# Feed-forward, causal multi-head attention and second feed-forward over 4096 tokens

A Trainium2 kernel in raw Bass, and a series of changes to it. Each change is traced through the code, then its result is given.

The kernel runs a feed-forward half, causal attention with 16 heads of width 16, and a second feed-forward half over 4096 tokens in tiles of 512. PE does the matmuls and transposes into eight PSUM banks, ACT the GELU, the exponentials and copies, DVE the statistics, residuals and row maxima, Pool the biases and masks, and SP most of the DMA, with semaphore counts as the only ordering between engines. The first 92 row-maximum items (`MX_AHEAD`) of head 0 run beside the first feed-forward half. Attention then walks 2304 units in groups of three, with PE's maxima 92 items ahead of the scores. DVE reduces each maximum into `MXP`, and `split_step` turns finished rows into a softmax shift that SP loads back through `load_m`.

## The inputs

The reference program's inputs, by name, type and shape:

~~~text
L0_attn_x: float32 [1, 4096, 256]
L0_attn_WQ: float32 [16, 16, 256]
L0_attn_WK: float32 [16, 16, 256]
L0_attn_WV: float32 [16, 16, 256]
L0_attn_WO: float32 [16, 256, 16]
L0_ffn_W_exp: float32 [256, 1024]
L0_ffn_b_exp: float32 [1024]
L0_ffn_up_weights: float32 [10, 512, 2, 2]
L0_ffn_up_bias: float32 [1024]
L0_ffn_down_weights: float32 [10, 512, 2, 2]
L0_ffn_W_con: float32 [1024, 256]
L0_ffn_b_con: float32 [256]
L0_ffn_down_bias: float32 [256]
~~~

## The kernel

This version passes the check below. Parts that the changes do not touch are left out, as marked.

~~~python
import concourse.bass as bass
from concourse import mybir
from contextlib import ExitStack
f32 = mybir.dt.float32
f32r = mybir.dt.float32r
i32 = mybir.dt.int32
bf16 = mybir.dt.bfloat16
ALU = mybir.AluOpType
ACT = mybir.ActivationFunctionType
AX = mybir.AxisListType
S, D, H, DH = 4096, 256, 16, 16
HID, STAGES = 1024, 10
P = 128
TILE = 512
NT = S // TILE
NB = S // P
BT = TILE // P
DK = D // P
HB = HID // P
INNER = 7
DV = DH + 1
PARTS = 2
GROUPS = 3
NEXT = 64
SC = GROUPS * DH
SM = SC + PARTS
EPS = 1e-5
RSQRT_BITS = 0x5F3759DF
ORDER = [5, 4, 3, 2, 1, 0, 6, 7]
RANK = {j: ORDER.index(j) for j in ORDER}
CH = [(j, c) for j in ORDER for c in range(j, -1, -1)]
NCH = len(CH)
LAST = {j: max(n for n, (a, _) in enumerate(CH) if a == j) for j in range(NT)}
NMX = NCH * BT
AHEAD = 23
UNITS = [(j, c, k) for j, c in CH for k in range(BT)]
NU = len(UNITS)
UNIT_N = H * NU
GROUP = 3
GROUP_N = UNIT_N // GROUP + 1
VALUES_BEHIND = 3
S_BANKS = 3
P_BUFFERS = 8
K_FIRST = {c: min(n for n, (_, a) in enumerate(CH) if a == c) for c in range(NT)}
FIRST_ROWS = 4
MX0 = [[(CH.index((j, c)), qs) for c in range(j, -1, -1) for qs in range(BT) if CH.index((j, c)) < AHEAD]
       for j in range(NT)]
MX0_START = [sum(len(m) for m in MX0[:j]) for j in range(NT)]
H_AHEAD = 6
MX0_FIRST = (BT - 1) * BT
LAST_LEFT = len(MX0[NT - 2]) - 4
SLICE = 2 * 16
WO_AT, XT_AT = (24, 25, 26, 28), 37
O_BUFFERS = 3
Q32 = 32
MAX_BANKS = (4, 5, 7, 3)
O_BANK = 6
def w_offset(s):
    return 2 * HB * (2 ** s - 1)
def place(j):
    return (j + 2) % NT
W_LEN = w_offset(INNER)
MU_ORDER = (0, 2, 1, 3)
def program(nc, x, w_exp_t, up_w, outer, down_w, w_con, b_con, down_b, wq, wk, wv, wo, out):
    ctx = ExitStack()
    with ctx:
        def sb(name, shape, dt=f32):
            return ctx.enter_context(nc.sbuf_tensor(name, shape, dt))
        def sem(name):
            return ctx.enter_context(nc.semaphore(name))
        X = sb("X", [P, NB, D])
        OA = sb("OA", [P, NB, D])
        V = sb("V", [P, NB, H, DV])
        KT = sb("KT", [P, S])
        QT = sb("QT", [P, S])
        PG = sb("PG", [P, HB, TILE])
        PB = [PG[:, i, :] for i in range(P_BUFFERS)]
        VH = sb("VH", [P, NB, DV])
        MU, MUL = sb("MU", [P, DK, HID]), sb("MUL", [P, DK, HID])
        MD = sb("MD", [P, HB, D])
        WQ, WK, WO = (sb(n, [P, DK, D]) for n in ("WQ", "WK", "WO"))
        XN = sb("XN", [P, BT, D])
        XTH, XTL = (sb(n, [P, DK, TILE]) for n in ("XTH", "XTL"))
# ... lines 84 to 86 left out
        WH, WL = W2[:, 0, :, :, :], W2[:, 1, :, :, :]
        G = PG
# ... lines 89 to 92 left out
        OS = [OS3[:, i, :] for i in range(O_BUFFERS)]
        MASK = sb("MASK", [P, TILE + 3 * P], bf16)
        ident = sb("ident", [P, P])
        SQRT_FIRST = sb("SQRT_FIRST", [P, 1])
        EXP_FIRST = sb("EXP_FIRST", [P, 1])
        OUTER = sb("OUTER", [P, 2 * 48 + HB])
        DU, DD = (OUTER[:, 48 * i:48 * (i + 1)].rearrange("p (s g e) -> p s g e", s=3, g=4) for i in range(2))
        UB = OUTER[:, 96:96 + HB]
        GB = sb("GB", [P, HB])
        OB = sb("OB", [P, D])
        OB2 = OS3[:, 0:D // P, :].rearrange("p a b -> p (a b)")
        BNS = sb("BNS", [P, NB, 6])
        LN = sb("LN", [P, 4, NB])
        MEAN = sb("MEAN", [P, NB])
        RSTD = sb("RSTD", [P, NB])
        MXP = sb("MXP", [P, NB, NT])
        NEGM = sb("NEGM", [P, NB // 2])
        MP = sb("MP", [P, 2, PARTS, NB // 2])
        MT = [sb(f"MT{i}", [P, Q32]) for i in range(2)]
        PS = ctx.enter_context(nc.psum_tensor("PS", [P, 8 * 512], f32))
        def bank(b, n=512):
            return PS[:, b * 512:b * 512 + n]
        def tr_bank(seq):
            return 4 if seq == seq_f2(0) else 0
        def y_bank(b, y=None):
            return bank((4 if y == Y_W0 else 6) + b % 2, D)
        TURNS = []
# ... lines 120 to 122 left out
        def turn_bank(kind, i):
            return 2 + TURNS.index((kind, i)) % 2
        def before_in_bank(kind, i):
            n = TURNS.index((kind, i))
            return TURNS[n - 2] if n >= 2 else None
        GH, GL = (t[:, :].rearrange("p (b t) -> p b t", b=HB) for t in (KT, QT))
        MDH = W2[:, :, :, :, :].rearrange("p a w k d -> p (a w k d)")[:, 0:HB * D].rearrange("p (b d) -> p b d", b=HB)
        MDL = X2[:, :, :, :].rearrange("p a k t -> p (a k t)").rearrange("p (b d) -> p b d", b=HB)
        CK, CQ, NK, NQ = KT[0:NEXT, :], QT[0:NEXT, :], KT[NEXT:P, :], QT[NEXT:P, :]
        oa = OA[:, :, :].rearrange("p a b -> p (a b)")
        vv = V[:, :, :, :].rearrange("p a b c -> p (a b c)")
        g_ = G[:, :, :].rearrange("p a b -> p (a b)")
        def wide(i):
            return oa[:, i * DK * TILE:(i + 1) * DK * TILE].rearrange("p (k t) -> p k t", k=DK)
        OT, SUMS, XT2B = [wide(i) for i in range(2)], [wide(2 + i) for i in range(2)], wide(4)
        def fold_scratch(t):
            w, a = t[:, 0:W_LEN], FOLD_A
            return dict(w=w, a=[t[:, a:a + HID], t[:, a + HID:a + 2 * HID]])
        FOLD_A = 2 * HB * (D + 1)
        FU, FD = fold_scratch(oa), fold_scratch(vv)
        V_TAIL = NB * H * DV - DK * D
        WV = vv[:, V_TAIL:V_TAIL + DK * D].rearrange("p (k d) -> p k d", k=DK)
        BW = D + 1
        WE = g_[:, 0:HB * BW].rearrange("p (b d) -> p b d", b=HB)
        WC = MD
        T0 = oa[:, 0:HB * BW].rearrange("p (b d) -> p b d", b=HB)
        T1 = oa[:, HB * BW:2 * HB * BW].rearrange("p (b d) -> p b d", b=HB)
        TT = oa[:, FOLD_A + HID:FOLD_A + HID + HB * BW].rearrange("p (b d) -> p b d", b=HB)
        AT = oa[:, FOLD_A:FOLD_A + HID]
        def wc_block(b):
            return WC[:, b, :]
        o_parts = nc.dram_tensor("o_parts", [H, Q32, S], f32).ap()
        scratch = {n: nc.dram_tensor(f"{n}_parts", [PARTS, H * DH, S], f32).ap() for n in "qk"}
# ... lines 156 to 175 left out
        v_ps, v_ev = sem("v_ps"), sem("v_ev")
        att_init = sem("att_init")
        ld_ck, ld_cq, ld_nk, ld_nq = ([sem(f"ld_{n}{t}") for t in range(NT)] for n in ("ck", "cq", "nk", "nq"))
        m_ld = [sem("m_ld0"), sem("m_ld1")]
        m_ld_n = [sem("m_ld_n0"), sem("m_ld_n1")]
        st_ps, exp_done, masked, pv_done = sem("st_ps"), sem("exp_done"), sem("masked"), sem("pv_done")
        vh_rdy = [sem(f"vh_rdy{t}") for t in range(NT)]
        mx_ps, mx_red, m_step, mt_ev = (sem(n) for n in ("mx_ps", "mx_red", "m_step", "mt_ev"))
        os_ev, out_done = sem("os_ev"), sem("out_done")
        mdh_rdy, mdl_rdy, gl_rdy = sem("mdh_rdy"), sem("mdl_rdy"), sem("gl_rdy")
        passed = [sem(f"passed_{e}") for e in ("pool", "dve", "pe", "sp")]
        FREE_Y, FREE_H, FREE_QK, FREE_V, FREE_MX = 2, 4, 4, 2, 2
        def seq_f(t):
            return 2 * t - 1 if t else 0
        def seq_p(t):
            return 2 * t + 2 if t < NT - 1 else 2 * NT - 1
        def seq_f2(k):
            return 2 * NT + k
        def tile_at(k):
            return ORDER[k]
        def y_w(t):
            return NT + 2 * t - 1
        def y_f2(t):
            return NT + 2 * t + 2
        Y_W0, Y_LAST = NT, 3 * NT - 1
        def mx0_beside(t):
            late = [(t - 2, i) for i in range(MX0_FIRST, len(MX0[t - 2]))] if t >= 2 else []
            soon = [(t - 1, i) for i in range(min(MX0_FIRST, len(MX0[t - 1])))] if 1 <= t < NT else []
            if t == NT - 1:
                soon = soon[:LAST_LEFT]
            if t == NT:
                late = [(NT - 2, i) for i in range(LAST_LEFT, len(MX0[NT - 2]))]
            return [late[i:i + 2] for i in range(0, len(late), 2)], soon
        def pair(late, place):
            k = ("h5", "qk", "h7", "v").index(place)
            return late[k] if k < len(late) else []
        def beside_y(late, soon, t, b):
            left = [item for p in late[3 if t == NT - 1 else 4:] for item in p] if t < NT else []
            return (left[BT:] + soon)[BT * (b - 1):BT * b] if b else left[0:BT]
        x_v = x.rearrange("(t b p) d -> t p b d", p=P, b=BT)
        def tile_blocks(t):
            return slice(t * BT, (t + 1) * BT)
        def block_at(t, b):
            return slice(t * BT + b, t * BT + b + 1)
        def inner_landed(s):
            return 16 * (1 if 2 ** s < 32 else P // 2 ** s)
# ... lines 222 to 232 left out
        A_FINAL = (INNER - 1) % 2
# ... lines 234 to 243 left out
        def mix_src(down, k, b):
            if k == 0:
                return wc_block(b) if down else bank(b, BW)
            w = D if down else BW
            return (T0, T1)[k % 2][:, b, 0:w]
        def mix_dst(down, k, b):
            w = D if down else BW
            return (T1, T0)[k % 2][:, b, 0:w]
        O_SUM = bank(O_BANK, P)
        MX_AHEAD = AHEAD * BT
        MX_UNITS = UNIT_N - MX_AHEAD
        def unit(u):
            h, i = divmod(u, NU)
            return h, i // BT, *UNITS[i]
        def group_units(g):
            return range(GROUP * g, min(GROUP * (g + 1), UNIT_N))
        def ends_tile(u):
            _, _, _, c, k = unit(u)
            return c == 0 and k == BT - 1
# ... lines 263 to 267 left out
            first = stop
        def tile_ended(n):
            h, n = divmod(n, NCH)
            return [(h, j) for j in range(NT) if 0 <= h < H and LAST[j] == n]
        def max_item(u):
            return u + MX_AHEAD
        def split_items(i):
            h, grp = divmod(i, 2)
            first, last = (LAST[ORDER[FIRST_ROWS - 1]] + 1) * BT if grp else 0, NU if grp else (
                LAST[ORDER[FIRST_ROWS - 1]] + 1) * BT
            return [h * NU + m - MX_AHEAD for m in range(first, last) if h * NU + m >= MX_AHEAD]
        def split_group(i):
            return split_items(i)[-1] // GROUP + 1
        def splits_in(g):
            return [(i, k) for i in range(1, 2 * H) for k in range(4) if split_group(i) + k // GROUP == g]
        def mx_bank(u):
            return MAX_BANKS[u % len(MAX_BANKS)]
        def inner_weights(eng, src, dst, s, sig):
            n = 2 ** s
            rows = src[s].rearrange("a e -> (a e)").rearrange("(g x) -> g x", x=HB * 2 * n)
            w = dst[:, w_offset(s):w_offset(s + 1)]
            if n < 32:
                eng.dma_start(w, rows.unsqueeze(1).to_broadcast([P // n, n, HB * 2 * n])).then_inc(sig, 16)
            else:
                for g in range(P // n):
                    eng.dma_start(w[g * n:(g + 1) * n], rows[g:g + 1].to_broadcast([n, HB * 2 * n])).then_inc(sig, 16)
        block = ctx.enter_context(nc.Block())
        @block.sync
        def _(sp):
# ... lines 297 to 312 left out
            def load_k(kt, h, c, sig):
                ts, hs = slice(c * TILE, (c + 1) * TILE), slice(h * DH, (h + 1) * DH)
                sp.dma_start(kt[0:2 * DH, ts], scratch["k"][0:2, hs, ts]).then_inc(sig, 16)
                sp.dma_start(kt[2 * DH:3 * DH, ts], scratch["k"][0:1, hs, ts]).then_inc(sig, 16)
            def load_q(qt, h, j, sig):
                ts, hs = slice(j * TILE, (j + 1) * TILE), slice(h * DH, (h + 1) * DH)
                to = slice(place(j) * TILE, (place(j) + 1) * TILE)
                sp.dma_start(qt[0:2 * DH, to], scratch["q"][0:1, hs, ts].to_broadcast([2, DH, TILE])).then_inc(sig, 16)
                sp.dma_start(qt[2 * DH:3 * DH, to], scratch["q"][1:2, hs, ts]).then_inc(sig, 16)
            def load_m(i):
# ... lines 323 to 330 left out
            def store_sums(h, j):
                q = h * NT + RANK[j]
                sp.wait_ge(os_ev, q + 1)
                sp.dma_start(o_parts[h, :, j * TILE:(j + 1) * TILE].rearrange("v (b t) -> b v t", b=BT),
                             OS[q % O_BUFFERS][:, :]).then_inc(os_out[q % O_BUFFERS], 16)
# ... lines 336 to 347 left out
            for t in range(NT):
                for w in range(4):
                    sp.wait_ge(parts_done, t * 4 + w + 1 + FREE_QK)
                    dst = scratch["q" if w < 2 else "k"][:, (w % 2) * P:(w % 2 + 1) * P, t * TILE:(t + 1) * TILE]
                    sp.dma_start(dst.rearrange("a p t -> p a t"), SP3[w][:, :, :]
                                 ).then_inc(parts_out[w], 16)
                    if w == 1:
                        if t == NT - 1:
                            load_m(0)
                        sp.wait_ge(parts_out[0], 16 * (t + 2))
                        load_q(NQ, 0, t, ld_nq[t])
                        load_q(CQ, 0, t, ld_cq[t])
                if t == 0:
                    sp.wait_ge(att_init, 1)
                sp.wait_ge(parts_out[2], 16 * (t + 2))
                load_k(NK, 0, t, ld_nk[t])
                load_k(CK, 0, t, ld_ck[t])
            for w in (1, 3):
                sp.wait_ge(parts_out[w], 16 * (NT + 1))
            def split_slot(i):
                return (split_group(i) + 2) * GROUP // BT - 2
            for s in range(-AHEAD, H * NCH + 3):
                for i in range(1, 2 * H):
                    if split_slot(i) == s - 1:
                        load_m(i)
                h, n = divmod(s + AHEAD, NCH)
                j, c = CH[n] if h < H - 1 else (0, 1)
                if j == NT - 1 or c == 0:
                    sp.wait_ge(mx_ps, max(h * NMX + BT * (n + 1), AHEAD * BT))
                    sp.sem_inc(passed[3], 1)
                    if j == NT - 1:
# ... lines 379 to 407 left out
        def _(pool):
            seq = [0]
            def link(ins):
                seq[0] += 1
                ins.then_inc(pool_seq, 1)
                pool.wait_ge(pool_seq, seq[0])
            link(nc.gpsimd.memset(ident[:, :], 0.0))
            nc.gpsimd.affine_select(out=ident[:, :], in_=ident[:, :], compare_op=ALU.not_equal, fill=1.0, base=0,
                                    pattern=[[-1, P]], channel_multiplier=1).then_inc(const_rdy, 1)
            link(nc.gpsimd.memset(MASK[:, :], 0.0))
            nc.gpsimd.affine_select(out=MASK[:, :], in_=MASK[:, :], compare_op=ALU.is_ge, fill=-1e30, base=3 * P,
                                    pattern=[[-1, TILE + 3 * P]], channel_multiplier=1).then_inc(const_rdy, 1)
            pool.wait_ge(const_rdy, 2)
            nc.gpsimd.memset(NK[NEXT // 2:NEXT, :], 1.0)
            nc.gpsimd.memset(CK[NEXT // 2:NEXT, :], 1.0).then_inc(att_init, 1)
            pool.wait_ge(att_init, 1)
            inner_product(nc.gpsimd, FD, link, in_down)
            pool.sem_inc(a_down, 1)
            def add_bias(t, n):
                pool.wait_ge(xn_rdy, n + 1)
                nc.gpsimd.tensor_tensor(X[:, tile_blocks(t), :], X[:, tile_blocks(t), :],
                                        OB[:, :].unsqueeze(1).to_broadcast([P, BT, D]), ALU.add).then_inc(xb_rdy, 1)
            pool.wait_ge(ob_rdy, 1)
            for t in range(NT):
                add_bias(t, seq_f(t))
            def copy_v(h, c):
                if h:
                    pool.wait_ge(pv_done, (h - 1) * NU + (CH.index((NT - 1, c)) + 1) * BT)
                    pool.sem_inc(passed[0], 1)
                nc.gpsimd.tensor_copy(VH[:, c * BT:(c + 1) * BT, :],
                                      V[:, c * BT:(c + 1) * BT, h, :]).then_inc(vh_rdy[c], 1)
            def mask(u):
                _, _, j, c, kb = unit(u)
                if j == c:
                    pool.wait_ge(exp_done, u + 1)
                    pool.sem_inc(passed[0], 1)
                    tri = PB[u % P_BUFFERS][:, kb * P:(kb + 1) * P]
                    nc.gpsimd.affine_select(out=tri, in_=tri, compare_op=ALU.is_ge, fill=0.0, base=0,
                                            pattern=[[1, P]], channel_multiplier=-1).then_inc(masked, 1)
            def copies_v_in(g):
                for u in group_units(g - 2) if g >= 2 else ():
                    h, _, j, c, k = unit(u)
                    if j == NT - 1 and k == BT - 1 and h < H - 1:
                        copy_v(h + 1, c)
            pool.wait_ge(v_ev, NT * BT + FREE_V)
            for c in ORDER:
                copy_v(0, c)
            for g in range(GROUP_N):
                for u in group_units(g):
                    mask(u)
                copies_v_in(g)
            def low_hidden(k):
                for b in range(HB):
                    pool.wait_ge(gelu_done, (k + NT) * HB + b + 1 + FREE_H)
                    nc.gpsimd.tensor_tensor(GL[:, b, :].bitcast(f32r), G[:, b, :], GH[:, b, :], ALU.subtract
                                            ).then_inc(gl_rdy, 1)
            for k in range(NT):
# ... lines 465 to 467 left out
        def _(act):
# ... lines 469 to 472 left out
            nc.scalar.dma_start(OUTER[:, :], outer).then_inc(in_d, 16)
            act.wait_ge(const_rdy, 1)
            nc.scalar.activation(SQRT_FIRST[:, :], ident[:, 0:1], ACT.Sqrt)
            def std(k, cols):
                act.wait_ge(var_rdy, k + 1)
                nc.scalar.activation(LN[:, 3, cols], LN[:, 2, cols], ACT.Sqrt).then_inc(std_rdy, 1)
            def mix_a_side(down, stages, blocks=range(HB)):
                for k, b, ia, ib, wa, wb in mix_steps(down):
                    if k not in stages or b not in blocks:
                        continue
                    if k:
                        act.wait_ge(mix_v, HB * (k - 1 + 3 * down) + b + 1)
                    else:
                        act.wait_ge(fold_ps, (b | 1) + 1)
                    nc.scalar.activation(TT[:, b, 0:D if down else BW], mix_src(down, k, ia), ACT.Copy,
                                         scale=wa).then_inc(mix_a, 1)
            std(0, slice(0, 2 * BT))
            act.wait_ge(in_d, 16)
            mix_a_side(0, (0, 1, 2))
            for n, i in enumerate(MU_ORDER):
                act.wait_ge(mu_ps, n + 1)
                nc.scalar.activation(MU[:, i // 2, (i % 2) * 512:(i % 2 + 1) * 512].bitcast(f32r), bank(2 + n), ACT.Copy
                                     ).then_inc(mu_ev, 1)
# ... lines 496 to 506 left out
            def take_md():
                for i in range(2):
                    act.wait_ge(at_ps, i + 1)
                    nc.scalar.activation(AT[:, i * 512:(i + 1) * 512], bank(6 + i), ACT.Copy).then_inc(at_ev, 1)
                for i in range(4):
                    act.wait_ge(md_ps, i + 1)
                    nc.scalar.activation(MD[:, 2 * i:2 * i + 2, :].rearrange("p a b -> p (a b)"), bank(5 + i % 3), ACT.Copy,
                                         scale=0.5).then_inc(md_ev, 1)
            def high_weights():
                act.wait_ge(in_proj, 64)
                for i, w in enumerate((WQ, WK, WV)):
                    nc.scalar.activation(WH[:, i, :, :].bitcast(f32r), w[:, :, :], ACT.Copy
                                         ).then_inc(w_high, 1)
            def high_parts(t):
                for w in range(4):
                    act.wait_ge(parts_out[w], t * 16 + 16)
                    act.wait_ge(qk_ps, t * 4 + w + 1)
                    nc.scalar.activation(SP3[w][:, 0, :].bitcast(f32r), bank(turn_bank("qk", t * 4 + w)), ACT.Copy).then_inc(hi_done, 1)
            def take_v(t, blocks=range(BT)):
                for b in blocks:
                    act.wait_ge(v_ps, t * BT + b + 1)
                    nc.scalar.activation(V[:, t * BT + b, :, 0:DH],
                                         y_bank(b).rearrange("p (h v) -> p h v", v=DH), ACT.Copy
                                         ).then_inc(v_ev, 1)
            for t in range(NT + 1):
                if t == NT:
# ... lines 533 to 536 left out
                    nc.scalar.activation(EXP_FIRST[:, :], ident[:, 0:1], ACT.Exp)
                    act.wait_ge(tr_ps, seq_p(t - 1) + 1)
                    nc.scalar.activation(X2H[:, 1, :].bitcast(f32r), bank(1), ACT.Copy).then_inc(x2_half, 1)
                if t == 0:
                    gelus(0, 0, (0, 1))
# ... lines 542 to 553 left out
                    take_md()
                    high_weights()
                    std(1, slice(0, NB - 2 * BT))
                    nc.scalar.activation(SQRT_FIRST[:, :], ident[:, 0:1], ACT.Gelu)
                if t and t != NT - 1:
                    take_v(t - 1)
            def exponential(u):
                _, _, j, c, k = unit(u)
                q0 = P * k if j == c else 0
                if u >= P_BUFFERS:
                    act.wait_ge(pv_done, u - P_BUFFERS + 1)
                act.wait_ge(st_ps, u + 1)
                nc.scalar.activation(PB[u % P_BUFFERS][:, q0:TILE], bank(u % S_BANKS)[:, q0:TILE],
                                     ACT.Exp, scale=1.0 / DH ** 0.5).then_inc(exp_done, 1)
            def take_sums(u):
                h, _, j, _, _ = unit(u)
                act.wait_ge(pv_done, u + 1)
                q = h * NT + RANK[j]
                if q >= O_BUFFERS:
                    act.wait_ge(os_out[q % O_BUFFERS], 16 * (q // O_BUFFERS))
                nc.scalar.activation(OS[q % O_BUFFERS][:, :], O_SUM, ACT.Copy).then_inc(os_ev, 1)
            for g in range(GROUP_N):
                for u in group_units(g):
                    exponential(u)
                for u in VALUES_IN[g]:
                    if ends_tile(u):
                        take_sums(u)
            for k in range(NT - 1):
                if k:
                    act.wait_ge(gl_rdy, k * HB)
                gelus(k + NT, y_f2(k) - 1)
                std(k + NT + 3, slice(0, BT))
            act.wait_ge(gl_rdy, (NT - 1) * HB)
            gelus(2 * NT - 1, Y_LAST)
        @block.vector
        def _(dve):
            seq = [0]
            def link(ins):
                seq[0] += 1
                ins.then_inc(dve_seq, 1)
                dve.wait_ge(dve_seq, seq[0])
            dve.sem_inc(y_ev, FREE_Y)
            dve.sem_inc(parts_done, FREE_QK)
# ... lines 597 to 600 left out
            def stats(t, b):
                nc.vector.bn_stats(BNS[:, block_at(t, b), :].rearrange("p o s -> p (o s)"),
                                   X[:, block_at(t, b), :].rearrange("p o d -> p (o d)")).then_inc(bns_done, 1)
            def first_stats(t):
                dve.wait_ge(x_in[t], 16)
                for b in range(BT):
                    stats(t, b)
            for t in range(2):
                first_stats(t)
            def finish_stats(k, cols, w, done, before_std=None, here=False):
                def step(ins, n):
                    ins.then_inc(ln_step, 1)
                    dve.wait_ge(ln_step, 5 * k + n)
                L = [LN[:, i, 0:w] for i in range(4)]
# ... lines 615 to 642 left out
            def normalize(dst, t, before):
                if before is not None:
                    dve.wait_ge(tr_ps, before)
                for b in range(BT):
                    last = nc.vector.tensor_scalar(
                        dst[:, b, :], X[:, block_at(t, b), :].rearrange("p o d -> p (o d)"),
                        MEAN[:, block_at(t, b)], RSTD[:, block_at(t, b)], ALU.subtract, ALU.mult)
                last.then_inc(xn_rdy, 1)
# ... lines 651 to 660 left out
            def scale_down():
                for k, b, ia, ib, wa, wb in mix_steps(1):
                    if k == 0:
                        nc.vector.tensor_scalar(TT[:, b, 0:D], mix_src(1, 0, ia), wa, None, ALU.mult).then_inc(mix_a, 1)
            def take_transposed_parts(t, seq):
                dve.wait_ge(tr_ps, seq + 1)
                b = tr_bank(seq) * 512
                src = PS[:, b:b + DK * 512].rearrange("p (k t) -> p k t", k=DK)
                nc.vector.tensor_copy(XTH[:, :, :].bitcast(f32r), src).then_inc(xt_high, 1)
                dve.wait_ge(xt_high, t + 1)
                nc.vector.tensor_tensor(XTL[:, :, :].bitcast(f32r), src, XTH[:, :, :], ALU.subtract
                                        ).then_inc(xt_rdy, 1)
# ... lines 673 to 677 left out
            def projected_parts(t):
                dve.wait_ge(tr_ps, seq_p(t) + 1)
                src = PS[:, 0:DK * 512].rearrange("p (k t) -> p k t", k=DK)
                nc.vector.tensor_copy(X2H[:, :, :].bitcast(f32r), src).then_inc(x2_high, 1)
                dve.wait_ge(x2_high, t + 1)
                nc.vector.tensor_tensor(X2L[:, :, :].bitcast(f32r), src, X2H[:, :, :], ALU.subtract
                                        ).then_inc(xt_rdy, 1)
            def projected_parts_last(t):
                dve.wait_ge(tr_ps, seq_p(t) + 1)
                nc.vector.tensor_copy(X2H[:, 0, :].bitcast(f32r), bank(0)).then_inc(x2_high, 1)
                dve.wait_ge(x2_high, t + 1)
                nc.vector.tensor_tensor(X2L[:, 0, :].bitcast(f32r), bank(0), X2H[:, 0, :], ALU.subtract
                                        ).then_inc(x2_rdy, 1)
                dve.wait_ge(x2_half, 1)
                nc.vector.tensor_tensor(X2L[:, 1, :].bitcast(f32r), bank(1), X2H[:, 1, :], ALU.subtract
                                        ).then_inc(xt_rdy, 1)
            def low_projections():
                for i, w in enumerate((WQ, WK, WV)):
                    dve.wait_ge(w_high, i + 1)
                    nc.vector.tensor_tensor(WL[:, i, :, :].bitcast(f32r), w[:, :, :], WH[:, i, :, :], ALU.subtract
                                            ).then_inc(w_low, 1)
            def low_weights():
                for n, i in enumerate(MU_ORDER):
                    cols = slice((i % 2) * 512, (i % 2 + 1) * 512)
                    dve.wait_ge(mu_ev, n + 1)
                    nc.vector.tensor_tensor(MUL[:, i // 2, cols].bitcast(f32r), bank(2 + n), MU[:, i // 2, cols],
                                            ALU.subtract).then_inc(mu_low, 1)
            def split_step(g, grp, k):
                i = 2 * g + grp
                nb = NB // 2
                r = NEGM[:, :]
                mp = [MP[:, grp, a, :] for a in range(PARTS)]
                if k == 0:
                    ready = split_items(i)[-1] + 1 + MX_AHEAD + FREE_MX if i else MX_AHEAD + FREE_MX
                    dve.wait_ge(mx_red, ready)
                    ins = nc.vector.tensor_reduce(r, MXP[:, (1 - grp) * nb:(2 - grp) * nb, :], AX.X, ALU.max,
                                                  negate=True)
                else:
                    dve.wait_ge(m_step, i * 3 + k)
                    if k == 1:
                        ins = nc.vector.tensor_copy(mp[0].bitcast(f32r), r)
                    elif k == 2:
                        ins = nc.vector.tensor_tensor(mp[1].bitcast(f32r), r, mp[0], ALU.subtract)
                    else:
                        ins = nc.vector.transpose(MT[grp][:, :], MP[:, grp, :, :].rearrange("p a b -> p (a b)"))
                ins.then_inc(m_step if k < 3 else mt_ev, 1)
            def residual_block(t, y, b, beside=()):
                for item in beside:
                    maximum0(*item)
                dve.wait_ge(y_ps, y * BT + b + 2)
                xb = X[:, block_at(t, b), :].rearrange("p o d -> p (o d)")
                nc.vector.tensor_tensor(xb, y_bank(b, y), xb, ALU.add).then_inc(y_ev, 1)
            def residual_stats(t, y):
                for b in range(BT):
                    dve.wait_ge(y_ev, y * BT + b + 1 + FREE_Y)
                    stats(t, b)
            def low_parts(t, beside):
                for w in range(4):
                    u = t * 4 + w
                    dve.wait_ge(hi_done, u + 1)
                    nc.vector.tensor_tensor(SP3[w][:, 1, :].bitcast(f32r), bank(turn_bank("qk", u)), SP3[w][:, 0, :],
                                            ALU.subtract).then_inc(parts_done, 1)
                    if w == 1:
                        for item in beside:
                            maximum0(*item)
            def maximum0(j, i):
                n, qs = MX0[j][i]
                maximum(MX0_START[j] + i, n, qs)
            def maximum(seq, n, qs, b=None):
                j, c = CH[n]
                b = 4 + qs % 2 if b is None else b
                dve.wait_ge(mx_ps, seq + 1)
                dst = MXP[:, BT * place(j) + qs, c:c + 1]
                if j == c:
                    w = (qs + 1) * P
                    s = bank(b, w)
                    dve.sem_inc(passed[1], 1)
                    nc.vector.tensor_tensor_reduce(out=s, in0=s, in1=MASK[:, 3 * P - qs * P:3 * P - qs * P + w],
                                                   scale=1.0, scalar=-3e38, op0=ALU.add, op1=ALU.max,
                                                   accum_out=dst).then_inc(mx_red, 1)
                else:
                    nc.vector.tensor_reduce(dst, bank(b), AX.X, ALU.max).then_inc(mx_red, 1)
            for t in range(NT + 1):
                late, soon = mx0_beside(t)
                if t == 0:
                    low_weights()
                    dve.wait_ge(mix_v, 3 * HB)
                    nc.vector.tensor_tensor(GB[:, :], T1[:, :, D], UB, ALU.add).then_inc(gb_rdy, 1)
                    dve.wait_ge(gb_rdy, 1)
                    dve.wait_ge(in_wc, 16)
# ... lines 768 to 770 left out
                    link(nc.vector.tensor_tensor(OB[:, :], OB[:, :], OB2[:, :], ALU.add))
                    nc.vector.tensor_scalar(OB[:, :], OB[:, :], 0.5, None, ALU.mult).then_inc(ob_rdy, 1)
                else:
                    finish_stats(t + 1, slice((t - 1) * BT, t * BT), BT, NB + t * BT,
# ... lines 775 to 777 left out
                    projected_parts_last(t - 1)
                elif t:
                    projected_parts(t - 1)
                for item in pair(late, "h5") if t < NT else late[0] + late[1]:
                    maximum0(*item)
                if t == NT:
                    for k in range(4):
                        split_step(0, 0, k)
                if t:
                    low_parts(t - 1, pair(late, "qk") if t < NT else ())
                if t + 1 < NT:
                    normalize(XN, t + 1, seq_f(t) + 1)
                if t < NT:
                    for item in pair(late, "h7"):
                        maximum0(*item)
                if t == 0:
                    for i in range(2, NT):
                        first_stats(i)
                if t + 1 < NT:
                    take_transposed_parts(t + 1, seq_f(t + 1))
                if t < NT:
                    for item in pair(late, "v") if t != NT - 1 else ():
                        maximum0(*item)
                    dve.wait_ge(xb_rdy, t + 1)
                    for b in range(BT):
                        residual_block(t, t, b, beside_y(late, soon, t, b))
                        if t:
                            dve.wait_ge(y_ev, t * BT + b + 1 + FREE_Y)
                            stats(t, b)
                        if t == 0 and b == 1:
                            finish_stats(1, slice(2 * BT, NB), NB - 2 * BT, NB)
                            low_projections()
                            dve.wait_ge(at_ps, 2)
                            dve.wait_ge(w_low, 3)
                            nc.vector.memset(V[:, :, :, DH:DV], 1.0)
                    if t == 0:
                        residual_stats(t, t)
            dve.wait_ge(v_ev, NT * BT + FREE_V)
            nc.vector.memset(O_SUM, 0.0).then_inc(att_init, 1)
            for g in range(GROUP_N):
                steps = splits_in(g)
                for u in group_units(g):
                    if u < MX_UNITS:
                        _, n, _, _, qs = unit(max_item(u))
                        maximum(max_item(u), n, qs, mx_bank(u))
                    for i, k in steps[u % GROUP:u % GROUP + 1]:
                        split_step(*divmod(i, 2), k)
            def scaled(k):
                dve.wait_ge(ld_o[k % 2], 16 * 2 * DK * (k // 2 + 1))
                ot, sums = OT[k % 2], SUMS[k % 2]
                link(nc.vector.reciprocal(sums[:, :, :], sums[:, :, :]))
                nc.vector.tensor_tensor(XT2B[:, :, :], ot[:, :, :], sums[:, :, :], ALU.mult).then_inc(ot_rdy, 1)
            def projected(k, y):
                t = tile_at(k)
                for b in range(BT):
                    residual_block(t, y, b)
                residual_stats(t, y)
                finish_stats(k + NT + 2, tile_blocks(t), BT, 2 * NB + k * BT + BT, here=k == 0)
# ... lines 836 to 839 left out
            dve.wait_ge(mdh_rdy, 1)
            nc.vector.tensor_tensor(MDL.bitcast(f32r), MD[:, :, :], MDH, ALU.subtract).then_inc(mdl_rdy, 1)
            take_transposed_parts(NT, seq_f2(0))
            for k in range(NT - 1):
# ... lines 844 to 856 left out
        def _(pe):
# ... lines 858 to 861 left out
            AU, AD = FU["a"][A_FINAL], FD["a"][A_FINAL]
# ... lines 863 to 865 left out
            def transposes(src, src_rdy, n, seq):
                pe.wait_ge(src_rdy, n + 1)
                if not (isinstance(seq, int) and seq == 0):
                    pe.wait_ge(xt_rdy, seq)
                for k in range(DK):
                    for b in range(BT):
                        last = nc.tensor.transpose(bank(tr_bank(seq) + k)[:, b * P:(b + 1) * P],
                                                   src[:, b, k * P:(k + 1) * P], ident[:, :])
                last.then_inc(tr_ps, 1)
            def turn_free(kind, i):
                before = before_in_bank(kind, i)
                if before and before[0] == "h":
                    pe.wait_ge(gelu_done, before[1] + 1 + FREE_H)
                elif before:
                    pe.wait_ge(parts_done, before[1] + 1 + FREE_QK)
# ... lines 881 to 898 left out
            def up_block(b, dst, beside=()):
                for k in range(DK):
# ... lines 901 to 903 left out
                    if k < DK - 1:
                        for item in beside:
                            maximum0(*item)
                last.then_inc(h_ps, 1)
            def v_blocks(t, behind_v, beside=()):
                pe.wait_ge(xt_rdy, seq_p(t) + 1)
                for b in range(BT):
# ... lines 911 to 920 left out
                    for k in range(DK):
                        high, low = WH[:, 2, k, :], WL[:, 2, k, :]
                        for i, (x, wt) in enumerate(((X2H, high), (X2H, low), (X2L, high))):
                            last = mm(y_bank(b), x[:, k, cols].bitcast(f32r), wt.bitcast(f32r),
                                      start=(k == 0 and i == 0), stop=(k == DK - 1 and i == 2))
                    last.then_inc(v_ps, 1)
            def y_block(b, lhs, rhs, nk, beside=(), y=None):
                for k in range(nk):
                    last = mm(y_bank(b, y), lhs[:, k, b * P:(b + 1) * P], rhs[:, k, :],
                              start=(k == 0), stop=(k == nk - 1))
                    if k % 4 == 3:
                        for item in beside[k // 4 * 2:k // 4 * 2 + 2]:
                            maximum0(*item)
                last.then_inc(y_ps, 1)
            def maximum0(j, i):
                seq = MX0_START[j] + i
                if i == 0:
                    pe.wait_ge(ld_nk[j], SLICE)
                    pe.wait_ge(ld_nq[j], SLICE)
                if i == 1:
                    pe.wait_ge(ld_ck[j], SLICE)
                    pe.wait_ge(ld_cq[j], SLICE)
                pe.wait_ge(mx_red, seq + 1)
                maximum(seq, *MX0[j][i], lower=i % 2 == 1)
            def maximum(seq, n, qs, b=None, lower=False):
                j, c = CH[n]
                w = (qs + 1) * P if j == c else TILE
                q, k = (CQ, CK) if lower else (NQ, NK)
                mm(bank(4 + qs % 2 if b is None else b, w), q[0:SC, (BT * place(j) + qs) * P:(BT * place(j) + qs + 1) * P].bitcast(f32r),
                   k[0:SC, c * TILE:c * TILE + w].bitcast(f32r), start=True, stop=True).then_inc(mx_ps, 1)
            def bank_free(u):
                before = u - len(MAX_BANKS)
                if u < 2:
                    pe.wait_ge(mx_red, MX_AHEAD - 1 + u + FREE_MX)
                elif u == 2:
                    pe.wait_ge(v_ev, NT * BT + FREE_V)
                elif before >= 0:
                    pe.wait_ge(mx_red, max_item(before) + 1 + FREE_MX)
            transposes(XN, xn_rdy, seq_f(0), seq_f(0))
            for n, i in enumerate(MU_ORDER):
                pe.wait_ge(mix_v, 2 * HB + 4 * (i % 2) + 4)
                for k in range(4):
                    last = nc.tensor.transpose(bank(2 + n)[:, k * P:(k + 1) * P],
                                               T1[:, (i % 2) * 4 + k, (i // 2) * P:(i // 2 + 1) * P], ident[:, :])
                last.then_inc(mu_ps, 1)
            for t in range(NT + 1):
                late, soon = mx0_beside(t)
                if t < NT:
                    pe.wait_ge(xt_rdy, seq_f(t) + 1)
                    for b in range(H_AHEAD):
                        if t and b == H_AHEAD - 2:
# ... lines 972 to 1068 left out
            def y_blocks(y, blocks, lhs, rhs, nk):
                for b in blocks:
                    pe.wait_ge(y_ev, y * BT + b + 1)
                    y_block(b, lhs, rhs, nk, y=y)
# ... lines 1073 to 1109 left out
            def up2(k):
                pe.wait_ge(xt_rdy, seq_f2(k) + 1)
                for b in range(HB):
                    pe.wait_ge(gelu_done, (k + NT) * HB + b + 1)
                    up_block(b, bank(2 + b % 4))
# ... lines 1115 to 1127 left out
def kernel(L0_attn_x, L0_attn_WQ, L0_attn_WK, L0_attn_WV, L0_attn_WO, L0_ffn_W_exp, L0_ffn_b_exp,
# ... lines 1129 to 1132 left out
    def by_partition(w):
        w = np.asarray(w).reshape(STAGES, HID // 2, 4)
        inner = [w[s].reshape(HB, P >> (s + 1), 2 ** s, 2, 2).transpose(1, 4, 0, 3, 2).reshape(HID // 2, 4)
                 for s in range(INNER)]
        return np.stack(inner)
    def outer_by_partition(w):
        w = np.asarray(w).reshape(STAGES, HID // 2, 4)[INNER:STAGES]
        return w.reshape(STAGES - INNER, HID // (2 * P), P, 4).transpose(2, 0, 1, 3).reshape(P, -1)
    def heads_last(w):
        return np.asarray(w).transpose(2, 0, 1).reshape(D, H * DH)
# ... lines 1143 to 1159 left out
    ins = [nc.dram_tensor(n, a.shape, f32, kind="ExternalInput").ap() for n, a in arrays.items()]
    out = nc.dram_tensor("out", (S, D), f32, kind="ExternalOutput").ap()
# ... lines 1162 to 1165 left out
~~~

## The check

Each version is built for the chip and then run in the instruction-level simulator with its race detector on. The run must end, and the outputs must be finite and agree with the reference within bounds. A version can fail by a data race (a PSUM bank conflict among them), a semaphore race, a deadlock, NaN or inf, wrong values, a read of memory that it has not written, or a refusal by the build. The simulator fills memory that was never written with NaN and refuses most reads of bytes that still belong to an earlier tile.

## Change 1, to the kernel above

~~~diff
--- before.py
+++ after.py
@@ -21,6 +21,7 @@
 DV = DH + 1
 PARTS = 2
 GROUPS = 3
+PART_AT = (0, 2, 1, 3)
 NEXT = 64
 SC = GROUPS * DH
 SM = SC + PARTS
@@ -38,7 +39,7 @@
 UNIT_N = H * NU
 GROUP = 3
 GROUP_N = UNIT_N // GROUP + 1
-VALUES_BEHIND = 3
+VALUES_BEHIND = GROUP
 S_BANKS = 3
 P_BUFFERS = 8
 K_FIRST = {c: min(n for n, (_, a) in enumerate(CH) if a == c) for c in range(NT)}
@@ -781,12 +782,14 @@
                 for item in pair(late, "h5") if t < NT else late[0] + late[1]:
                     maximum0(*item)
                 if t == NT:
+                    dve.wait_ge(mx_red, MX_AHEAD + FREE_MX)
+                    link(nc.vector.tensor_scalar(MXP[:, :, :], MXP[:, :, :], 0.5, None, ALU.mult))
                     for k in range(4):
                         split_step(0, 0, k)
+                if t + 1 < NT:
+                    normalize(XN, t + 1, seq_f(t) + 1)
                 if t:
                     low_parts(t - 1, pair(late, "qk") if t < NT else ())
-                if t + 1 < NT:
-                    normalize(XN, t + 1, seq_f(t) + 1)
                 if t < NT:
                     for item in pair(late, "h7"):
                         maximum0(*item)
@@ -800,7 +803,8 @@
                         maximum0(*item)
                     dve.wait_ge(xb_rdy, t + 1)
                     for b in range(BT):
-                        residual_block(t, t, b, beside_y(late, soon, t, b))
+                        beside = beside_y(late, soon, t, b)
+                        residual_block(t, t, b, beside[:2] if b == BT - 1 else beside)
                         if t:
                             dve.wait_ge(y_ev, t * BT + b + 1 + FREE_Y)
                             stats(t, b)
@@ -813,7 +817,7 @@
                     if t == 0:
                         residual_stats(t, t)
             dve.wait_ge(v_ev, NT * BT + FREE_V)
-            nc.vector.memset(O_SUM, 0.0).then_inc(att_init, 1)
+            nc.vector.memset(bank(O_BANK, 2 * P), 0.0).then_inc(att_init, 1)
             for g in range(GROUP_N):
                 steps = splits_in(g)
                 for u in group_units(g):
~~~

The change halves `MXP` before head 0's first `split_step`, moves `normalize` ahead of `low_parts`, caps the last residual block's `beside` list at two items, widens the `O_BANK` memset and adds or renames constants. Two things are to be checked: whether every item PE issues through `maximum0` is still reduced so `mx_red` reaches each awaited count, and whether all of `MXP` is written before it is scaled.

`MX0[0]` to `MX0[3]` hold 4, 8, 12 and 16 items, so `MX0_START` numbers them from 0, 4, 12 and 24. `beside_y` deals `soon` four at a time to b = 1, 2 and 3. Trips t = 1 and t = 2 leave b = 3 empty. Trip t = 3 gives it items 8 to 11 of `MX0[2]`, numbers 20 to 23, and `beside[:2]` makes DVE reduce only 20 and 21.

At t = 4 `late` is empty, so the next item on either engine is 24. PE's `pe.wait_ge(mx_red, seq + 1)` needs 25. DVE has reduced items 0 to 21, which is 22 increments; with the head start `FREE_MX` = 2, `mx_red` stands at 24. DVE's `dve.wait_ge(mx_ps, seq + 1)` for item 24 also needs 25, and PE can have issued only 0 to 23. Each waits for the other.

The scaling of `MXP` belongs to trip t == NT, behind a wait for `MX_AHEAD + FREE_MX` = 94. The circle closes four trips earlier, so the kernel stops before that line.

Verdict: it deadlocks.

Result: the version deadlocked.

~~~text
DeadlockException: Deadlock detected!
simulate(): machine quiescent with 17 timeline(s) still parked — deadlock:
  core 0 I-13286: parked on SemWait { wait: SyncWait { sync_type: semaphore, id: 226, ant_name: Some("mx_ps"), wait_mode: sem_ge_imm, wait_value: Some(25), wait_reg: None }, receive_overhead_ns: 11 }
  core 0 I-163: parked on SemWait { wait: SyncWait { sync_type: semaphore, id: 170, ant_name: Some("parts_done"), wait_mode: sem_ge_imm, wait_value: Some(21), wait_reg: None }, receive_overhead_ns: 0 }
  core 0 I-20214: parked on DeviceAcquire { device: Engine { engine: PE, component: WAIT_STAGE }, role: OTHER, parts: DeviceParts { mask: 65535, mode: 0 } }
[cut]
~~~

## Change 2, to the kernel above

This one passes the check and is taken as given; later changes start from it.

~~~diff
--- before.py
+++ after.py
@@ -39,8 +39,12 @@
 GROUP = 3
 GROUP_N = UNIT_N // GROUP + 1
 VALUES_BEHIND = 3
+FINAL_BEHIND = 3
 S_BANKS = 3
 P_BUFFERS = 8
+C_BUFFERS = 6
+FOLD_WIDTHS = (256, 128)
+FOLD_STEPS = 3 * len(FOLD_WIDTHS) - 1
 K_FIRST = {c: min(n for n, (_, a) in enumerate(CH) if a == c) for c in range(NT)}
 FIRST_ROWS = 4
 MX0 = [[(CH.index((j, c)), qs) for c in range(j, -1, -1) for qs in range(BT) if CH.index((j, c)) < AHEAD]
@@ -50,6 +54,7 @@
 MX0_FIRST = (BT - 1) * BT
 LAST_LEFT = len(MX0[NT - 2]) - 4
 SLICE = 2 * 16
+COPIED = frozenset(())
 WO_AT, XT_AT = (24, 25, 26, 28), 37
 O_BUFFERS = 3
 Q32 = 32
@@ -134,6 +139,7 @@
         g_ = G[:, :, :].rearrange("p a b -> p (a b)")
         def wide(i):
             return oa[:, i * DK * TILE:(i + 1) * DK * TILE].rearrange("p (k t) -> p k t", k=DK)
+        COPY = [oa[:, 5 * DK * TILE + i * TILE:5 * DK * TILE + (i + 1) * TILE] for i in range(C_BUFFERS)]
         OT, SUMS, XT2B = [wide(i) for i in range(2)], [wide(2 + i) for i in range(2)], wide(4)
         def fold_scratch(t):
             w, a = t[:, 0:W_LEN], FOLD_A
@@ -179,6 +185,7 @@
         m_ld = [sem("m_ld0"), sem("m_ld1")]
         m_ld_n = [sem("m_ld_n0"), sem("m_ld_n1")]
         st_ps, exp_done, masked, pv_done = sem("st_ps"), sem("exp_done"), sem("masked"), sem("pv_done")
+        mx_copied, fold_step, mx_folded = sem("mx_copied"), sem("fold_step"), sem("mx_folded")
         vh_rdy = [sem(f"vh_rdy{t}") for t in range(NT)]
         mx_ps, mx_red, m_step, mt_ev = (sem(n) for n in ("mx_ps", "mx_red", "m_step", "mt_ev"))
         os_ev, out_done = sem("os_ev"), sem("out_done")
@@ -271,6 +278,19 @@
             return [(h, j) for j in range(NT) if 0 <= h < H and LAST[j] == n]
         def max_item(u):
             return u + MX_AHEAD
+        def copied(u):
+            _, _, j, c, _ = unit(max_item(u))
+            return u < MX_UNITS and j != c and max_item(u) % NU in COPIED
+        def items_in(g):
+            return [u for u in group_units(g) if u < MX_UNITS]
+        def finals_in(g):
+            return [u for u in items_in(g - FINAL_BEHIND) if copied(u)] if g >= FINAL_BEHIND else []
+        COPY_N = {u: n for n, u in enumerate(u for u in range(MX_UNITS) if copied(u))}
+        COPIES = list(COPY_N)
+        RED_N = {}
+        for g in range(GROUP_N):
+            for u in finals_in(g) + [u for u in items_in(g) if not copied(u)]:
+                RED_N[u] = MX_AHEAD + FREE_MX + len(RED_N) + 1
         def split_items(i):
             h, grp = divmod(i, 2)
             first, last = (LAST[ORDER[FIRST_ROWS - 1]] + 1) * BT if grp else 0, NU if grp else (
@@ -365,7 +385,7 @@
             for w in (1, 3):
                 sp.wait_ge(parts_out[w], 16 * (NT + 1))
             def split_slot(i):
-                return (split_group(i) + 2) * GROUP // BT - 2
+                return (split_group(i) + 2) * GROUP // BT
             for s in range(-AHEAD, H * NCH + 3):
                 for i in range(1, 2 * H):
                     if split_slot(i) == s - 1:
@@ -444,6 +464,23 @@
                     tri = PB[u % P_BUFFERS][:, kb * P:(kb + 1) * P]
                     nc.gpsimd.affine_select(out=tri, in_=tri, compare_op=ALU.is_ge, fill=0.0, base=0,
                                             pattern=[[1, P]], channel_multiplier=-1).then_inc(masked, 1)
+            def fold(u):
+                n = COPY_N[u]
+                c = COPY[n % C_BUFFERS]
+                pool.wait_ge(mx_copied, n + 1)
+                steps = FOLD_STEPS * n
+                for k, w in enumerate(FOLD_WIDTHS):
+                    done = steps + 3 * k
+                    d = c[:, w:2 * w]
+                    nc.gpsimd.tensor_tensor(d, d, c[:, 0:w], ALU.subtract).then_inc(fold_step, 1)
+                    pool.wait_ge(fold_step, done + 1)
+                    nc.gpsimd.tensor_scalar(d, d, 0.0, None, ALU.max).then_inc(fold_step, 1)
+                    pool.wait_ge(fold_step, done + 2)
+                    last = nc.gpsimd.tensor_tensor(c[:, 0:w], d, c[:, 0:w], ALU.add)
+                    if w != FOLD_WIDTHS[-1]:
+                        last.then_inc(fold_step, 1)
+                        pool.wait_ge(fold_step, done + 3)
+                last.then_inc(mx_folded, 1)
             def copies_v_in(g):
                 for u in group_units(g - 2) if g >= 2 else ():
                     h, _, j, c, k = unit(u)
@@ -455,6 +492,9 @@
             for g in range(GROUP_N):
                 for u in group_units(g):
                     mask(u)
+                for u in items_in(g):
+                    if copied(u):
+                        fold(u)
                 copies_v_in(g)
             def low_hidden(k):
                 for b in range(HB):
@@ -557,6 +597,8 @@
                     nc.scalar.activation(SQRT_FIRST[:, :], ident[:, 0:1], ACT.Gelu)
                 if t and t != NT - 1:
                     take_v(t - 1)
+            for w in range(1, 4):
+                act.wait_ge(parts_out[w], 16 * (NT + 1))
             def exponential(u):
                 _, _, j, c, k = unit(u)
                 q0 = P * k if j == c else 0
@@ -565,6 +607,12 @@
                 act.wait_ge(st_ps, u + 1)
                 nc.scalar.activation(PB[u % P_BUFFERS][:, q0:TILE], bank(u % S_BANKS)[:, q0:TILE],
                                      ACT.Exp, scale=1.0 / DH ** 0.5).then_inc(exp_done, 1)
+            def copy_maxima(u):
+                n = COPY_N[u]
+                if n >= C_BUFFERS:
+                    act.wait_ge(mx_red, RED_N[COPIES[n - C_BUFFERS]])
+                act.wait_ge(mx_ps, max_item(u) + 1)
+                nc.scalar.activation(COPY[n % C_BUFFERS], bank(mx_bank(u)), ACT.Copy).then_inc(mx_copied, 1)
             def take_sums(u):
                 h, _, j, _, _ = unit(u)
                 act.wait_ge(pv_done, u + 1)
@@ -575,6 +623,9 @@
             for g in range(GROUP_N):
                 for u in group_units(g):
                     exponential(u)
+                for u in items_in(g):
+                    if copied(u):
+                        copy_maxima(u)
                 for u in VALUES_IN[g]:
                     if ends_tile(u):
                         take_sums(u)
@@ -708,7 +759,7 @@
                 r = NEGM[:, :]
                 mp = [MP[:, grp, a, :] for a in range(PARTS)]
                 if k == 0:
-                    ready = split_items(i)[-1] + 1 + MX_AHEAD + FREE_MX if i else MX_AHEAD + FREE_MX
+                    ready = max(RED_N[u] for u in split_items(i)) if i else MX_AHEAD + FREE_MX
                     dve.wait_ge(mx_red, ready)
                     ins = nc.vector.tensor_reduce(r, MXP[:, (1 - grp) * nb:(2 - grp) * nb, :], AX.X, ALU.max,
                                                   negate=True)
~~~

## Change 3, on top of change 2

~~~diff
--- before.py
+++ after.py
@@ -54,7 +54,7 @@
 MX0_FIRST = (BT - 1) * BT
 LAST_LEFT = len(MX0[NT - 2]) - 4
 SLICE = 2 * 16
-COPIED = frozenset(())
+COPIED = frozenset(m for m in range(NU) if m % 6 == 1)
 WO_AT, XT_AT = (24, 25, 26, 28), 37
 O_BUFFERS = 3
 Q32 = 32
~~~

The change fills `COPIED` with every sixth item, so ACT runs `copy_maxima` and Pool runs `fold` for the off-diagonal ones, while the DVE and PE code stays as it is. Two things are to be checked: whether `bank_free` holds PE until `copy_maxima` has read `bank(mx_bank(u))`, and whether the `mx_red` wait in `copy_maxima` ensures that `fold` has finished with the reused `COPY` buffer.

From item 92 on, the first with `m % 6 == 1` is 97, chunk (6, 3), off the diagonal. So u = 5 is the first copied unit, and `mx_bank(5)` is `MAX_BANKS[1]`, bank 5. `bank_free(9)` has before = 5 and waits for `mx_red` >= 97 + 1 + 2 = 100, which DVE's reductions supply. It does not cover ACT's read.

DVE still calls `maximum(max_item(u), n, qs, mx_bank(u))` for every u below `MX_UNITS`. For u = 5 it waits for `mx_ps` >= 98 and reads bank 5. `copy_maxima(5)` has n = 0, skips the `mx_red` wait, waits for the same `mx_ps` >= 98 and reads bank 5. Nothing orders the two reads. The Trainium skill's PSUM page counts two engines in one bank and quadrant as a collision, reads included. PE's refill comes later, because PE first waits for DVE's read.

At n = 6 `copy_maxima` waits for `RED_N[5]` = 105, which DVE reaches by plain reductions. `fold` signals `fold_step` and `mx_folded`, and `copy_maxima` waits for neither, but that reuse comes six copies later than the bank conflict.

Verdict: it fails with a data race.

Result: the version failed with a data race.

~~~text
PsumBankConflict: PSUM bank conflict (core 0): Activation READ(PS) and the earlier DVE READ(PS) both use PSUM bank 5, partitions 0-31, and nothing orders them: the earlier instruction is DVE instruction #580 and engine Activation is only synchronized with DVE instructions through #576. Two engines may not access one 2048-byte PSUM bank within the same 32-partition quadrant at the same time, reads included and whether or not their bytes overlap (here partitions 0-127 on DVE and 0-127 on Activation): the bank is one single-ported RAM per partition and the hardware does not arbitrate. On trn2 the NEFF runs to completion and NRT reports TRAINIUM_NC_ERROR_TYPE_PSUM_COLLISION (NRT_EXEC_COMPLETED_WITH_ERR, code 1004), a colliding read can return corrupted data and a colliding Activation or DVE write is mostly dropped; measured for every pairing of a PE write, an Activation read or write and a DVE read or write in one block, clean across quadrants and across banks. Order the two with a semaphore wait, or put them on different banks. (neuron-cc's scheduler fences such pairs, in a pass concourse does not run; Tile serializes the accesses to each PSUM bank.)
[cut]
~~~

## Change 4, on top of change 2

~~~diff
--- before.py
+++ after.py
@@ -42,7 +42,7 @@
 FINAL_BEHIND = 3
 S_BANKS = 3
 P_BUFFERS = 8
-C_BUFFERS = 6
+C_BUFFERS = 5
 FOLD_WIDTHS = (256, 128)
 FOLD_STEPS = 3 * len(FOLD_WIDTHS) - 1
 K_FIRST = {c: min(n for n, (_, a) in enumerate(CH) if a == c) for c in range(NT)}
@@ -54,7 +54,7 @@
 MX0_FIRST = (BT - 1) * BT
 LAST_LEFT = len(MX0[NT - 2]) - 4
 SLICE = 2 * 16
-COPIED = frozenset(())
+COPIED = frozenset(m for m in range(NU) if m % 6 == 1)
 WO_AT, XT_AT = (24, 25, 26, 28), 37
 O_BUFFERS = 3
 Q32 = 32
@@ -140,6 +140,7 @@
         def wide(i):
             return oa[:, i * DK * TILE:(i + 1) * DK * TILE].rearrange("p (k t) -> p k t", k=DK)
         COPY = [oa[:, 5 * DK * TILE + i * TILE:5 * DK * TILE + (i + 1) * TILE] for i in range(C_BUFFERS)]
+        FOLD = oa[:, NB * D - 256:NB * D]
         OT, SUMS, XT2B = [wide(i) for i in range(2)], [wide(2 + i) for i in range(2)], wide(4)
         def fold_scratch(t):
             w, a = t[:, 0:W_LEN], FOLD_A
@@ -468,15 +469,14 @@
                 n = COPY_N[u]
                 c = COPY[n % C_BUFFERS]
                 pool.wait_ge(mx_copied, n + 1)
-                steps = FOLD_STEPS * n
+                d, steps = FOLD, FOLD_STEPS * n
                 for k, w in enumerate(FOLD_WIDTHS):
                     done = steps + 3 * k
-                    d = c[:, w:2 * w]
-                    nc.gpsimd.tensor_tensor(d, d, c[:, 0:w], ALU.subtract).then_inc(fold_step, 1)
+                    nc.gpsimd.tensor_tensor(d[:, 0:w], c[:, w:2 * w], c[:, 0:w], ALU.subtract).then_inc(fold_step, 1)
                     pool.wait_ge(fold_step, done + 1)
-                    nc.gpsimd.tensor_scalar(d, d, 0.0, None, ALU.max).then_inc(fold_step, 1)
+                    nc.gpsimd.tensor_scalar(d[:, 0:w], d[:, 0:w], 0.0, None, ALU.max).then_inc(fold_step, 1)
                     pool.wait_ge(fold_step, done + 2)
-                    last = nc.gpsimd.tensor_tensor(c[:, 0:w], d, c[:, 0:w], ALU.add)
+                    last = nc.gpsimd.tensor_tensor(c[:, 0:w], d[:, 0:w], c[:, 0:w], ALU.add)
                     if w != FOLD_WIDTHS[-1]:
                         last.then_inc(fold_step, 1)
                         pool.wait_ge(fold_step, done + 3)
@@ -865,10 +865,17 @@
                         residual_stats(t, t)
             dve.wait_ge(v_ev, NT * BT + FREE_V)
             nc.vector.memset(O_SUM, 0.0).then_inc(att_init, 1)
+            def final_maximum(u):
+                _, n, j, c, qs = unit(max_item(u))
+                dve.wait_ge(mx_folded, COPY_N[u] + 1)
+                nc.vector.tensor_reduce(MXP[:, BT * place(j) + qs, c:c + 1], COPY[COPY_N[u] % C_BUFFERS][:, 0:FOLD_WIDTHS[-1]],
+                                        AX.X, ALU.max).then_inc(mx_red, 1)
             for g in range(GROUP_N):
+                for u in finals_in(g):
+                    final_maximum(u)
                 steps = splits_in(g)
                 for u in group_units(g):
-                    if u < MX_UNITS:
+                    if u < MX_UNITS and not copied(u):
                         _, n, _, _, qs = unit(max_item(u))
                         maximum(max_item(u), n, qs, mx_bank(u))
                     for i, k in steps[u % GROUP:u % GROUP + 1]:
@@ -1005,8 +1012,10 @@
                     pe.wait_ge(mx_red, MX_AHEAD - 1 + u + FREE_MX)
                 elif u == 2:
                     pe.wait_ge(v_ev, NT * BT + FREE_V)
+                elif before >= 0 and copied(before):
+                    pe.wait_ge(mx_copied, COPY_N[before] + 1)
                 elif before >= 0:
-                    pe.wait_ge(mx_red, max_item(before) + 1 + FREE_MX)
+                    pe.wait_ge(mx_red, RED_N[before])
             transposes(XN, xn_rdy, seq_f(0), seq_f(0))
             for n, i in enumerate(MU_ORDER):
                 pe.wait_ge(mix_v, 2 * HB + 4 * (i % 2) + 4)
~~~

The change fills `COPIED`, has DVE finish copied items through `final_maximum`, lets PE free their banks on `mx_copied`, and moves the fold's temporary into one shared `FOLD` buffer beside five `COPY` buffers. Two things are to be checked: whether one `fold`'s last read of `FOLD` is ordered before the next `fold`'s first write, and whether `RED_N` matches the order in which DVE increments `mx_red`.

`FOLD` is columns 7936 to 8191 of `OA`, and the five `COPY` buffers end at 7680, so `FOLD` overlaps none of them, and every fold uses the same `FOLD`. Fold 0 raises `fold_step` three times in the 256 pass and twice in the 128 pass, to 5. Its last instruction, `last = nc.gpsimd.tensor_tensor(c[:, 0:w], d[:, 0:w], c[:, 0:w], ALU.add)`, reads `d[:, 0:128]` and raises only `mx_folded`. Fold 1 begins with `pool.wait_ge(mx_copied, n + 1)`, a count of 2 that ACT supplies without regard to fold 0, since n is below `C_BUFFERS`. It then writes `d[:, 0:256]`; its `fold_step` wait for 6 follows that write. Pool has waited on nothing that covers the last read.

The Trainium skill's GPSIMD page has each core finish its share of one instruction before the next, and both cover the same partitions, so a chip would not be harmed. The race detector still requires a wait.

`RED_N` is filled with `finals_in(g)` and then the uncopied items, and DVE's loop runs in that order: u = 5 follows ten direct reductions and gets 105. This place holds, and the unordered write to `FOLD` decides.

Verdict: it fails with a data race.

Result: the version failed with a data race.

~~~text
RaceCondition: Single-core race (core 0)
WRITE(OA) without proper synchronization with prior op READ(OA) which is Pool instruction #43, but this WRITE is only synchronized with Pool instructions through #42.
Prior Instruction I-2672 :  PL TensorTensor wait:S[fold_step]>=5 out=[dt.float32@OA_set+5120:[[8192, 128], [1, 128]]] in=[dt.float32@OA_set+7936:[[8192, 128], [1, 128]], dt.float32@OA_set+5120:[[8192, 128], [1, 128]]] op=AluOpType.add  update:S[mx_folded]++1
Current Instruction I-2674 :  PL TensorTensor wait:S[mx_copied]>=2 out=[dt.float32@OA_set+7936:[[8192, 128], [1, 256]]] in=[dt.float32@OA_set+5888:[[8192, 128], [1, 256]], dt.float32@OA_set+5632:[[8192, 128], [1, 256]]] op=AluOpType.subtract  update:S[fold_step]++1
~~~
